# TensorE start-up: filler matmuls between the weight transposes and the wait on the projected weights

A Trainium2 kernel in raw Bass, reviewed for correctness before it was run.

## The reference

~~~python
import numpy as np
import jax
import jax.numpy as jnp
def _softmax(x, axis=-1):
    return jax.nn.softmax(x, axis=axis)
def _gelu(x):
    return jax.nn.gelu(x, approximate=True)
def _silu(x):
    return jax.nn.silu(x)
def _sigmoid(x):
    return jax.nn.sigmoid(x)
def _layernorm(x, axis=-1, eps=1e-05):
    m = jnp.mean(x, axis=axis, keepdims=True)
    v = jnp.var(x, axis=axis, keepdims=True)
    return (x - m) / jnp.sqrt(v + eps)
def _scatter_add(tgt, idx, src, axis=0):
    return tgt.at[idx].add(src)
def _segment_sum(src, seg, n):
    return jax.ops.segment_sum(src, seg, n)
kernel_name = 'mk_adaln_d1_jaxref_r8_9a4510'
def setup_inputs(seed: int=0):
    np.random.seed(seed)
    _w = jnp.asarray
    def _L0_attn_setup():
        import jax, jax.numpy as jnp
        import numpy as np
        D_MODEL = 128
        D_HEAD = 64
        EPS = 1e-06
        def _forward(x, norm_w, Wq, Wk, Wv, wi_w, wi_b, wf_w, wf_b, Wo, bo, Wout):
            B, T, d_model = x.shape
            d = Wq.shape[0]
            scale = 1.0 / jnp.sqrt(jnp.asarray(d, x.dtype))
            normed = x * jax.lax.rsqrt(jnp.mean(x * x, axis=-1, keepdims=True) + EPS) * norm_w
            q = jnp.einsum('btm,dm->btd', normed, Wq) * scale
            k = jnp.einsum('btm,dm->btd', normed, Wk) * scale
            v = jnp.einsum('btm,dm->btd', normed, Wv)
            zi = jnp.einsum('btm,m->bt', normed, wi_w[0]) + wi_b[0]
            zf = jnp.einsum('btm,m->bt', normed, wf_w[0]) + wf_b[0]
            o = jax.nn.sigmoid(jnp.einsum('btm,dm->btd', normed, Wo) + bo)
            qT = jnp.moveaxis(q, 1, 0)
            kT = jnp.moveaxis(k, 1, 0)
            vT = jnp.moveaxis(v, 1, 0)
            ziT = jnp.moveaxis(zi, 1, 0)
            zfT = jnp.moveaxis(zf, 1, 0)
            oT = jnp.moveaxis(o, 1, 0)
            C0 = jnp.zeros((B, d, d), x.dtype)
            n0 = jnp.zeros((B, d), x.dtype)
            m0 = jnp.full((B,), -jnp.inf, x.dtype)
            def step(carry, inp):
                C, n, m = carry
                q_t, k_t, v_t, zi_t, zf_t, o_t = inp
                m_t = jnp.maximum(zf_t + m, zi_t)
                i_p = jnp.exp(zi_t - m_t)
                f_p = jnp.exp(zf_t + m - m_t)
                C_t = f_p[:, None, None] * C + i_p[:, None, None] * (v_t[:, :, None] * k_t[:, None, :])
                n_t = f_p[:, None] * n + i_p[:, None] * k_t
                Cq = jnp.einsum('bij,bj->bi', C_t, q_t)
                denom = jnp.maximum(jnp.abs(jnp.sum(n_t * q_t, axis=-1, keepdims=True)), 1.0)
                h = o_t * Cq / denom
                return ((C_t, n_t, m_t), h)
            (C_f, n_f, m_f), hT = jax.lax.scan(step, (C0, n0, m0), (qT, kT, vT, ziT, zfT, oT))
            h = jnp.moveaxis(hT, 0, 1)
            out = x + jnp.einsum('btd,md->btm', h, Wout)
            return out
        key = jax.random.key(seed)
        ks = jax.random.split(key, 12)
        s = 0.02
        B, T = (8, 256)
        return {'x': jax.random.normal(ks[0], (B, T, D_MODEL), dtype=jnp.float32), 'norm_w': jnp.ones((D_MODEL,), dtype=jnp.float32), 'Wq': jax.random.normal(ks[1], (D_HEAD, D_MODEL), dtype=jnp.float32) * s, 'Wk': jax.random.normal(ks[2], (D_HEAD, D_MODEL), dtype=jnp.float32) * s, 'Wv': jax.random.normal(ks[3], (D_HEAD, D_MODEL), dtype=jnp.float32) * s, 'wi_w': jax.random.normal(ks[4], (1, D_MODEL), dtype=jnp.float32) * s, 'wi_b': jnp.zeros((1,), dtype=jnp.float32), 'wf_w': jax.random.normal(ks[5], (1, D_MODEL), dtype=jnp.float32) * s, 'wf_b': jnp.zeros((1,), dtype=jnp.float32), 'Wo': jax.random.normal(ks[6], (D_HEAD, D_MODEL), dtype=jnp.float32) * s, 'bo': jnp.zeros((D_HEAD,), dtype=jnp.float32), 'Wout': jax.random.normal(ks[7], (D_MODEL, D_HEAD), dtype=jnp.float32) * s}
    _L0_attn_in = _L0_attn_setup()
    def _L0_ffn_setup():
        import jax, jax.numpy as jnp
        import numpy as np
        HIDDEN = 128
        NUM_EXPERTS = 8
        TOP_K = 2
        B, S = (4, 128)
        key = jax.random.key(seed)
        ks = jax.random.split(key, 8)
        H, E = (HIDDEN, NUM_EXPERTS)
        sc = lambda fan_in: 1.0 / np.sqrt(fan_in)
        x = jax.random.normal(ks[0], (B, S, H), dtype=jnp.float32)
        Wr = jax.random.uniform(ks[1], (H, E), minval=-sc(H), maxval=sc(H), dtype=jnp.float32)
        br = jax.random.uniform(ks[2], (E,), minval=-sc(H), maxval=sc(H), dtype=jnp.float32)
        W1 = jax.random.uniform(ks[3], (E, H, 2 * H), minval=-sc(H), maxval=sc(H), dtype=jnp.float32)
        b1 = jax.random.uniform(ks[4], (E, 2 * H), minval=-sc(H), maxval=sc(H), dtype=jnp.float32)
        W2 = jax.random.uniform(ks[5], (E, 2 * H, H), minval=-sc(2 * H), maxval=sc(2 * H), dtype=jnp.float32)
        b2 = jax.random.uniform(ks[6], (E, H), minval=-sc(2 * H), maxval=sc(2 * H), dtype=jnp.float32)
        return {'x': x, 'Wr': Wr, 'br': br, 'W1': W1, 'b1': b1, 'W2': W2, 'b2': b2}
    _L0_ffn_in = _L0_ffn_setup()
    _L0_c = _w((lambda *s: np.random.randn(*s).astype(np.float32) * 0.05)(8, 128))
    _L0_wmod = _w((lambda *s: np.random.randn(*s).astype(np.float32) * 0.05)(128, 6 * 128) * 128 ** (-0.5))
    _d = {'L0_attn_x': _L0_attn_in['x'], 'L0_attn_norm_w': _L0_attn_in['norm_w'], 'L0_attn_Wq': _L0_attn_in['Wq'], 'L0_attn_Wk': _L0_attn_in['Wk'], 'L0_attn_Wv': _L0_attn_in['Wv'], 'L0_attn_wi_w': _L0_attn_in['wi_w'], 'L0_attn_wi_b': _L0_attn_in['wi_b'], 'L0_attn_wf_w': _L0_attn_in['wf_w'], 'L0_attn_wf_b': _L0_attn_in['wf_b'], 'L0_attn_Wo': _L0_attn_in['Wo'], 'L0_attn_bo': _L0_attn_in['bo'], 'L0_attn_Wout': _L0_attn_in['Wout'], 'L0_ffn_Wr': _L0_ffn_in['Wr'], 'L0_ffn_br': _L0_ffn_in['br'], 'L0_ffn_W1': _L0_ffn_in['W1'], 'L0_ffn_b1': _L0_ffn_in['b1'], 'L0_ffn_W2': _L0_ffn_in['W2'], 'L0_ffn_b2': _L0_ffn_in['b2'], 'L0_c': _L0_c, 'L0_wmod': _L0_wmod}
    _x0 = _d['L0_attn_x']
    _d['L0_attn_x'] = jax.random.normal(jax.random.fold_in(jax.random.key(seed), 1), (8, 512, 128), dtype=_x0.dtype)
    del _x0
    return _d
def reference(L0_attn_x, L0_attn_norm_w, L0_attn_Wq, L0_attn_Wk, L0_attn_Wv, L0_attn_wi_w, L0_attn_wi_b, L0_attn_wf_w, L0_attn_wf_b, L0_attn_Wo, L0_attn_bo, L0_attn_Wout, L0_ffn_Wr, L0_ffn_br, L0_ffn_W1, L0_ffn_b1, L0_ffn_W2, L0_ffn_b2, L0_c, L0_wmod):
    def _L0_attn_ref(x, norm_w, Wq, Wk, Wv, wi_w, wi_b, wf_w, wf_b, Wo, bo, Wout):
        import jax, jax.numpy as jnp
        import numpy as np
        D_MODEL = 128
        D_HEAD = 64
        EPS = 1e-06
        def _forward(x, norm_w, Wq, Wk, Wv, wi_w, wi_b, wf_w, wf_b, Wo, bo, Wout):
            B, T, d_model = x.shape
            d = Wq.shape[0]
            scale = 1.0 / jnp.sqrt(jnp.asarray(d, x.dtype))
            normed = x * jax.lax.rsqrt(jnp.mean(x * x, axis=-1, keepdims=True) + EPS) * norm_w
            q = jnp.einsum('btm,dm->btd', normed, Wq) * scale
            k = jnp.einsum('btm,dm->btd', normed, Wk) * scale
            v = jnp.einsum('btm,dm->btd', normed, Wv)
            zi = jnp.einsum('btm,m->bt', normed, wi_w[0]) + wi_b[0]
            zf = jnp.einsum('btm,m->bt', normed, wf_w[0]) + wf_b[0]
            o = jax.nn.sigmoid(jnp.einsum('btm,dm->btd', normed, Wo) + bo)
            qT = jnp.moveaxis(q, 1, 0)
            kT = jnp.moveaxis(k, 1, 0)
            vT = jnp.moveaxis(v, 1, 0)
            ziT = jnp.moveaxis(zi, 1, 0)
            zfT = jnp.moveaxis(zf, 1, 0)
            oT = jnp.moveaxis(o, 1, 0)
            C0 = jnp.zeros((B, d, d), x.dtype)
            n0 = jnp.zeros((B, d), x.dtype)
            m0 = jnp.full((B,), -jnp.inf, x.dtype)
            def step(carry, inp):
                C, n, m = carry
                q_t, k_t, v_t, zi_t, zf_t, o_t = inp
                m_t = jnp.maximum(zf_t + m, zi_t)
                i_p = jnp.exp(zi_t - m_t)
                f_p = jnp.exp(zf_t + m - m_t)
                C_t = f_p[:, None, None] * C + i_p[:, None, None] * (v_t[:, :, None] * k_t[:, None, :])
                n_t = f_p[:, None] * n + i_p[:, None] * k_t
                Cq = jnp.einsum('bij,bj->bi', C_t, q_t)
                denom = jnp.maximum(jnp.abs(jnp.sum(n_t * q_t, axis=-1, keepdims=True)), 1.0)
                h = o_t * Cq / denom
                return ((C_t, n_t, m_t), h)
            (C_f, n_f, m_f), hT = jax.lax.scan(step, (C0, n0, m0), (qT, kT, vT, ziT, zfT, oT))
            h = jnp.moveaxis(hT, 0, 1)
            out = x + jnp.einsum('btd,md->btm', h, Wout)
            return out
        return _forward(x, norm_w, Wq, Wk, Wv, wi_w, wi_b, wf_w, wf_b, Wo, bo, Wout)
    def _L0_ffn_ref(x, Wr, br, W1, b1, W2, b2):
        import jax, jax.numpy as jnp
        import numpy as np
        HIDDEN = 128
        NUM_EXPERTS = 8
        TOP_K = 2
        B, S = (4, 128)
        B_, S_, H = x.shape
        xf = x.reshape(-1, H)
        logits = xf @ Wr + br
        topk_w, topk_idx = jax.lax.top_k(logits, TOP_K)
        topk_w = jax.nn.softmax(topk_w, axis=-1)
        gate = jnp.sum(jax.nn.one_hot(topk_idx, NUM_EXPERTS, dtype=xf.dtype) * topk_w[..., None], axis=1)
        h = jax.nn.relu(jnp.einsum('th,ehf->etf', xf, W1) + b1[:, None, :])
        y = jnp.einsum('etf,efh->eth', h, W2) + b2[:, None, :]
        out = jnp.einsum('te,eth->th', gate, y)
        return out.reshape(B_, S_, H)
    x = L0_attn_x
    mod = (_silu(L0_c) @ L0_wmod).reshape(L0_c.shape[0], 6, 1, -1)
    sa, ca, ga, sb, cb, gb = (mod[:, 0], mod[:, 1], mod[:, 2], mod[:, 3], mod[:, 4], mod[:, 5])
    ga = (2 * (ga >= 0) - 1) * jnp.maximum(jnp.abs(ga), 0.25)
    gb = (2 * (gb >= 0) - 1) * jnp.maximum(jnp.abs(gb), 0.25)
    h = _layernorm(x, axis=-1) * (1 + ca) + sa
    x = x + ga * _L0_attn_ref(h, L0_attn_norm_w, L0_attn_Wq, L0_attn_Wk, L0_attn_Wv, L0_attn_wi_w, L0_attn_wi_b, L0_attn_wf_w, L0_attn_wf_b, L0_attn_Wo, L0_attn_bo, L0_attn_Wout)
    h = _layernorm(x, axis=-1) * (1 + cb) + sb
    x = x + gb * _L0_ffn_ref(h, L0_ffn_Wr, L0_ffn_br, L0_ffn_W1, L0_ffn_b1, L0_ffn_W2, L0_ffn_b2)
    return x
_drawn_inputs = setup_inputs
def setup_inputs(seed=0):
    import zlib
    import numpy as np
    out = dict(_drawn_inputs(seed))
    spreads = {'L0_attn_norm_w': (1.0, 0.6), 'L0_attn_bo': (0.0, 0.8)}
    factors = {'L0_attn_Wq': 8.0,
     'L0_attn_Wk': 8.0,
     'L0_attn_Wv': 8.0,
     'L0_attn_wi_w': 8.0,
     'L0_attn_wf_w': 8.0,
     'L0_attn_Wo': 8.0,
     'L0_attn_Wout': 8.0,
     'L0_ffn_br': 5.638,
     'L0_ffn_b1': 8.0,
     'L0_ffn_b2': 8.0}
    for name, (base, spread) in spreads.items():
        noise = np.random.default_rng([zlib.crc32(name.encode()), seed]).standard_normal(out[name].shape)
        drawn = base * np.exp(spread * noise) if base else spread * noise
        out[name] = jnp.asarray(drawn.astype(out[name].dtype))
    for name, factor in factors.items():
        out[name] = (out[name] * factor).astype(out[name].dtype)
    return out
~~~

## The kernel before

This version passed the check below.

Parts that the change does not touch are left out, as marked.

~~~python
import concourse.bass as bass
from concourse import mybir
from contextlib import ExitStack
def adaln_mlstm_moe_kernel(
    nc: bass.Bass,
    x_in: bass.AP,
    norm_w: bass.AP,
    Wq: bass.AP,
    Wk: bass.AP,
    Wv: bass.AP,
    wi_w: bass.AP,
    wi_b: bass.AP,
    wf_w: bass.AP,
    wf_b: bass.AP,
    Wo: bass.AP,
    bo: bass.AP,
    Wout: bass.AP,
    Wr: bass.AP,
    br: bass.AP,
    W1: bass.AP,
    b1: bass.AP,
    W2: bass.AP,
# ... lines 23 to 26 left out
):
# ... lines 28 to 30 left out
    ALU = mybir.AluOpType
    ACT = mybir.ActivationFunctionType
    P = 128
    B, T, D = x_in.shape
    DH = Wq.shape[0]
    E = Wr.shape[1]
    FF = W1.shape[2]
    NT = T // P
    NU = FF // P
    N = E * NU
    LAG = 3
    NMOD = wmod.shape[1] // D
    LN_EPS, RMS_EPS = 1e-5, 1e-6
    SCALE = float(DH) ** -0.5
    FAR = 1e30
    NZ = DH + 2
    NVO = NZ + DH
    NS = DH + 1
    LO = 32
    GK = LO + E
    R_C, R_B1, R_WI, R_WF, R_NORM, R_END = 0, B, B + E * NU, B + E * NU + 1, B + E * NU + 2, B + E * NU + 3
    WIDTH = [T - P * j for j in range(NT)]
    START = [sum(WIDTH[:j]) for j in range(NT)]
    NW = sum(WIDTH)
    CONSTS = 8 + E
    POOL_STEPS = (1, 8, 9, 10, 11, 12, 13, 14, 15)
    LAST_STEPS = (1, 4, 6, 8, 10, 12)
    ctx = ExitStack()
    with ctx:
        def sb(name, shape, dt=fp32):
            return ctx.enter_context(nc.sbuf_tensor(name, shape, dt))
        def sem(name):
            return ctx.enter_context(nc.semaphore(name))
# ... lines 64 to 151 left out
        bank = [ctx.enter_context(nc.psum_tensor(f"bank{k}", [P, 512], fp32)) for k in range(8)]
# ... lines 153 to 164 left out
        s_x_rest = sem("s_x_rest")
        s_const = sem("s_const")
        s_pool = sem("s_pool")
        s_colsT = sem("s_colsT")
# ... lines 169 to 267 left out
        def wait_apart(eng, of, value):
            value = eng.to_reg(value)
            eng.wait_ge(s_const, CONSTS)
            eng.wait_ge(of, value)
        def pool_steps(live):
# ... lines 273 to 308 left out
        def _(pool):
# ... lines 310 to 314 left out
            g.memset(far[:, :], 0.0).then_inc(s_pool, 1)
            g.memset(minus_half[:, :], -0.5).then_inc(s_const, 1)
            g.memset(qz[0:DH, :].bitcast(fp32), 0.0).then_inc(s_const, 1)
            pool.wait_ge(s_pool, 3)
            g.affine_select(out=ident[:, :], in_=ident[:, :], compare_op=ALU.not_equal, fill=1.0, base=0,
                            pattern=[[-1, P]], channel_multiplier=1).then_inc(s_const, 1)
            g.memset(ones[:, :], 1.0).then_inc(s_const, 1)
            g.memset(mean_col[:, :], 1.0 / D).then_inc(s_const, 1)
            g.memset(neg_row[:, :], -3e38).then_inc(s_const, 1)
            for e in range(E):
                g.memset(iota_e[:, e:e + 1], float(e)).then_inc(s_const, 1)
            g.affine_select(out=tri[:, :], in_=tri[:, :], compare_op=ALU.is_ge, fill=0.0, base=0,
                            pattern=[[1, P]], channel_multiplier=-1).then_inc(s_const, 1)
            g.affine_select(out=far[:, :], in_=far[:, :], compare_op=ALU.is_ge, fill=FAR, base=0,
                            pattern=[[1, P]], channel_multiplier=-1).then_inc(s_const, 1)
            pool.wait_ge(s_const, CONSTS)
            def norm(k, b, first=False):
                wait_apart(pool, s_mv[k], b + 1)
# ... lines 333 to 459 left out
        def _(dve):
# ... lines 461 to 501 left out
            v.tensor_tensor(mods[:, 5, :], sign_g[:, 1, :], mag_g[:, 1, :], ALU.mult).then_inc(s_dve0, 1)
            dve.wait_ge(s_const, CONSTS)
            def row_diag():
                dve.wait_ge(s_dve0, 3)
                v.tensor_tensor(diag_ga[:, :, :], ident[:, :].unsqueeze(1).to_broadcast([P, B, D]),
                                bcast(mods[:, 2, :], D), ALU.mult).then_inc(s_diag, 1)
            def row_weights():
                dve.wait_ge(s_gab, 2)
                for n in range(2):
                    v.scalar_tensor_tensor(wout_ga[:, 4 * n:4 * n + 4, :],
                                           bank[n][0:DH, :].rearrange("p (b d) -> p b d", b=4), 0.5,
                                           woutT[:, :].unsqueeze(1).to_broadcast([DH, 4, D]),
                                           ALU.mult, ALU.mult).then_inc(s_wga, 1)
            def b2_parts():
                dve.wait_ge(s_sel0, 3)
                v.tensor_copy(sel_r[:, :, :], sel).then_inc(s_sel, 1)
                v.memset(b2_hi[:, :].bitcast(fp32), 0.0)
                v.memset(b2_lo[:, :].bitcast(fp32), 0.0).then_inc(s_b2z, 1)
                dve.wait_ge(s_b2z, 1)
                dve.wait_ge(s_b2, 32)
                v.tensor_copy(b2_hi[0:E, :], b2_raw[0:E, :])
                v.tensor_copy(b2_hi[LO:LO + E, :], b2_raw[LO:LO + E, :]).then_inc(s_b2h, 1)
                dve.wait_ge(s_b2h, 1)
                v.tensor_tensor(b2_lo[0:E, :], b2_raw[0:E, :], b2_hi[0:E, :].bitcast(fp32), ALU.subtract).then_inc(s_b2l, 1)
            def scores_times_weights(m, j):
                src = (bC[:, 0:T], bA[:, 0:WIDTH[1]], bC[:, 0:WIDTH[2]], bA[:, WIDTH[1]:T])[j]
                dve.wait_ge(s_E, m * NT + (1, 2, 4, 3)[j])
                dve.wait_ge(s_S, m * NT + (1, 3, 4, 3)[j])
                w = ew[:, START[j]:START[j] + WIDTH[j]]
                v.tensor_tensor(w, w, src, ALU.mult).then_inc(s_P, 1)
            def body(b, end, start, ahead, live, first=False):
                m1, m2 = b + 1, b + 2
                def middle(t):
                    if end:
                        if t == 3:
                            dve.wait_ge(s_den, m1 * 2 + 2)
                            v.reciprocal(rden[:, :], den[:, :]).then_inc(s_rd, 1)
                        if t == 6:
                            wait_apart(dve, s_x1, m1 + 1)
                            norm_stats(1, m1)
                        if t == 11:
                            dve.wait_ge(s_lgp, m1 + 1)
                            v.tensor_tensor(lg[:, :, :], bC[:, 0:NT * E].rearrange("p (j e) -> p j e", j=NT),
                                            br_bc[:, :].unsqueeze(1).to_broadcast([P, NT, E]), ALU.add).then_inc(s_lg, 1)
                        if t == 12:
                            dve.wait_ge(s_mx, m1 + 1)
                            v.tensor_tensor(top_d[:, :], mx[:, :, 1], mx[:, :, 0], ALU.subtract).then_inc(s_td, 1)
                            for j in range(NT):
                                last = v.max_index(ix[:, j, :], mx[:, j, :], lg[:, j, :])
                            last.then_inc(s_ix, 1)
                        if t == 13:
                            dve.wait_ge(s_te, m1 + 1)
                            v.tensor_scalar(top_s[:, :], top_e2[:, :], 1.0, None, ALU.add).then_inc(s_ts, 1)
                            dve.wait_ge(s_ix, m1 + 1)
                            v.tensor_tensor(gate_a[:, :, :], iota_b, ix[:, :, 0:1].to_broadcast([P, NT, E]), ALU.is_equal)
                            v.tensor_tensor(gate_b[:, :, :], iota_b, ix[:, :, 1:2].to_broadcast([P, NT, E]), ALU.is_equal)
                    if start:
                        if t == 7:
                            dve.wait_ge(s_qkT, m2 + 1)
                            v.tensor_tensor(kk[0:DH, :], bB[DH:2 * DH, :], kk[DH:2 * DH, :].bitcast(fp32), ALU.subtract)
                            v.tensor_tensor(qq[DH:2 * DH, :], bB[0:DH, :], qq[0:DH, :].bitcast(fp32), ALU.subtract).then_inc(s_kqlo, 1)
                        if t == 8:
                            v.tensor_copy(qz[DH:2 * DH, :], qq[0:DH, :]).then_inc(s_qz, 1)
                        if t == 9:
                            dve.wait_ge(s_rms, m2 + 1)
                            v.tensor_tensor(rms2[:, :], rms[:, :], rms[:, :], ALU.mult).then_inc(s_rms2, 1)
                            v.reciprocal(rms_inv[:, :], rms[:, :])
                            v.tensor_copy(vs[:, :, DH], rms[:, :])
                    if ahead and t == 4:
                        norm_stats(0, b + 3)
                def after(t):
                    if end:
                        if t == 3:
                            dve.wait_ge(s_rd, m1 + 1)
                            v.tensor_tensor(hh[:, :, :], uh[:, :, :], bcast(rden[:, :], DH), ALU.mult).then_inc(s_hh, 1)
                        if t == 5:
                            dve.wait_ge(s_x1p, m1 + 1)
                            v.tensor_tensor(row(x_all, m1), row(x_all, m1), bC[:, :], ALU.add).then_inc(s_x1, 1)
                        if t == 6:
                            norm_aggr(1, m1)
                        if t == 11:
                            wait_apart(dve, s_lg, m1 + 1)
                            for j in range(NT):
                                last = v.max(mx[:, j, :], lg[:, j, :])
                            last.then_inc(s_mx, 1)
                        if t == 13:
                            dve.wait_ge(s_ts, m1 + 1)
                            v.reciprocal(top_g[:, 0, :], top_s[:, :]).then_inc(s_g1, 1)
                    if end and t == 13:
                        dve.wait_ge(s_g1, m1 + 1)
                        v.tensor_tensor(top_g[:, 1, :], top_g[:, 0, :], top_e2[:, :], ALU.mult).then_inc(s_g2, 1)
                        v.tensor_tensor(gate_a[:, :, :], gate_a[:, :, :], bcast(top_g[:, 0, :], E), ALU.mult)
                        dve.wait_ge(s_g2, m1 + 1)
                        v.tensor_tensor(gate_b[:, :, :], gate_b[:, :, :], bcast(top_g[:, 1, :], E), ALU.mult).then_inc(s_gab2, 1)
                        dve.wait_ge(s_gab2, m1 + 1)
                        v.tensor_tensor(gates[:, :, :], gate_a[:, :, :], gate_b[:, :, :], ALU.add).then_inc(s_gates, 1)
                    if start:
                        if t == 7:
                            dve.wait_ge(s_ms, m2 + 1)
                            v.tensor_scalar(ms_eps[:, :], bA[:, 0:NT], RMS_EPS, None, ALU.add).then_inc(s_mse, 1)
                        if t == 9:
                            dve.wait_ge(s_vz, m2 + 1)
                            for j in range(NT):
                                last = v.scalar_tensor_tensor(zo[:, j, :], vzo(j, NZ, NVO), rms[:, j:j + 1],
                                                              bo_bc[:, :], ALU.mult, ALU.add)
                            last.then_inc(s_zo, 1)
                            dve.wait_ge(s_vz, m2 + 1)
                            for j in range(NT):
                                last = v.scalar_tensor_tensor(zg[:, j, :], vzo(j, DH, NZ), rms[:, j:j + 1],
                                                              zb_bc[:, :], ALU.mult, ALU.add)
                            last.then_inc(s_z, 1)
                            wait_apart(dve, s_z, m2 + 1)
                            v.tensor_tensor_scan(zp[:, :], ones[:, 0:NT - 1], zg[:, 0:NT - 1, 1], 0.0, ALU.mult, ALU.add).then_inc(s_zp, 1)
                            dve.wait_ge(s_rms2, m2 + 1)
                            for h in range(2):
                                last = v.tensor_tensor(vs[:, 2 * h:2 * h + 2, 0:DH], vz[h][:, :, 0:DH],
                                                       bcast(rms2[:, 2 * h:2 * h + 2], DH), ALU.mult)
                            last.then_inc(s_v, 1)
                        if t == 11:
                            dve.wait_ge(s_F, m2 + 1)
                            v.tensor_tensor(a_col[:, :], zg[:, :, 0], bA[:, F0:F0 + NT], ALU.subtract).then_inc(s_a, 1)
                        if t == 12:
                            dve.wait_ge(s_aT, m2 + 1)
                            v.tensor_tensor_scan(m_row[0:1, :], bA[0:1, :], neg_row[0:1, :], -3e38, ALU.max, ALU.max).then_inc(s_M, 1)
                        if t == 13:
                            dve.wait_ge(s_Mb, m2 + 1)
                            v.tensor_tensor(mb[:, :, :], bB[:, :].rearrange("p (j t) -> p j t", j=NT),
                                            far[:, :].unsqueeze(1).to_broadcast([P, NT, P]), ALU.add).then_inc(s_mask, 1)
                        if t in (14, 15):
                            scores_times_weights(m2, t - 14)
                        if t == 16:
                            scores_times_weights(m2, 3)
                            scores_times_weights(m2, 2)
                    if ahead and t == 4:
                        if first:
                            dve.wait_ge(s_xn[0], 1)
                        norm_aggr(0, b + 3)
                for t in range(LAG, N + LAG):
                    if live(t):
                        n, k = t % N, t % 4
                        dve.wait_ge(s_gb, b * E + (t // NU + 1))
                        dve.wait_ge(s_hid, b * N + (t + 1))
                        v.tensor_tensor(hg[k][:, :], hid[k][:, :], gate_bank[n // NU % 2][:, :], ALU.mult).then_inc(s_hg, 1)
                    if t == N - 1 and end:
                        dve.wait_ge(s_ghi, m1 + 1)
                        v.tensor_tensor(row(gateT, m1)[LO:LO + E, :], gate_bank[0][0:E, :],
                                        row(gateT, m1)[0:E, :].bitcast(fp32), ALU.subtract).then_inc(s_glo, 1)
                    middle(t)
                    if live(t - 1) and (t - 1) % N not in pool_steps(live):
                        k = (t - 1) % 4
                        dve.wait_ge(s_hghi, b * N + t)
                        v.tensor_tensor(hg_lo[k][:, :], hg[k][:, :], hg_hi[k][:, :].bitcast(fp32), ALU.subtract).then_inc(s_lo_dve, 1)
                    after(t)
                    if first and t == 6:
                        row_diag()
                    if first and t == 17:
                        row_weights()
                    if first and t == 10:
                        b2_parts()
                if start:
                    dve.wait_ge(s_pv, m2 + 1)
                    v.tensor_tensor(den[:, :], pv[:, :, DH], rms_inv[:, :], ALU.max).then_inc(s_den, 1)
                    dve.wait_ge(s_th, m2 + 1)
                    v.scalar_tensor_tensor(uh[:, :, :], th[:, :, :], 1.0, pv[:, :, 0:DH], ALU.add, ALU.mult)
                    dve.wait_ge(s_den, m2 * 2 + 1)
                    v.scalar_tensor_tensor(den[:, :], pv[:, :, DH], -1.0, den[:, :], ALU.mult, ALU.max).then_inc(s_den, 1)
                if live(N - 1):
                    dve.wait_ge(s_yT, b + 1)
                    v.tensor_tensor(row(x_all, b), row(x_all, b), bC[:, :], ALU.add).then_inc(s_o, 1)
            F0 = 8
            pv = bA[:, 0:NT * NS].rearrange("p (j n) -> p j n", j=NT)
            vz = [k[:, 0:2 * NVO].rearrange("p (j n) -> p j n", j=2) for k in (bA, bB)]
            iota_b = iota_e[:, :].unsqueeze(1).to_broadcast([P, NT, E])
            dve.wait_ge(s_bc, 80)
            dve.wait_ge(s_x_row1, 16)
            body(-2, False, True, True, lambda n: False, first=True)
            dve.wait_ge(s_x_rest, 16)
            body(-1, True, True, True, lambda n: n >= N)
            with dve.Fori(0, B - 3) as b:
                body(b, True, True, True, lambda n: True)
            last_turns(body)
        @block.tensor
        def _(pe):
            t_ = nc.tensor
            def keep_busy(n):
                for _ in range(n):
                    t_.matmul(bank[3][:, 0:P], ident[:, :], ones[:, :], start=True, stop=True)
            pe.wait_ge(s_const, 3)
            pe.wait_ge(s_small, 80)
            t_.transpose(bank[0][:, 0:R_END], small_rows[:, :], ident[0:R_END, 0:R_END]).then_inc(s_colsT, 1)
            pe.wait_ge(s_silu, 1)
            pe.wait_ge(s_wmod, 16)
            for m in range(NMOD):
                last = t_.matmul(bank[4][:, m * B:(m + 1) * B], wmod_sb[:, m * D:(m + 1) * D], silu_c[:, :], start=True, stop=True)
            last.then_inc(s_mod, 1)
            pe.wait_ge(s_wqko, 48)
            pe.wait_ge(s_wvo, 32)
            t_.transpose(bank[1][:, 0:2 * DH], qk_raw[:, :], ident[:, :])
            t_.transpose(bank[2][:, 0:2 * DH], vo_raw[:, :], ident[:, :])
            t_.transpose(bank[3][0:DH, 0:D], wout_raw[:, :], ident[:, :]).then_inc(s_wT, 1)
            pe.wait_ge(s_proj, 1)
            pe.wait_ge(s_const, CONSTS)
            def row_weights(n):
                pe.wait_ge(s_diag, 1)
                t_.matmul(bank[n][:, :], ones[:, :], diag_ga[:, 4 * n:4 * n + 4, :].rearrange("p b d -> p (b d)"),
                          start=True, stop=True).then_inc(s_gab, 1)
            def scores(j, dst):
                t_.matmul(dst, kk[:, j * P:(j + 1) * P], qq[:, j * P:T], start=True, stop=False)
                t_.matmul(dst, kk[:, j * P:(j + 1) * P], qz[:, j * P:T], start=False, stop=True).then_inc(s_S, 1)
            def chain(b, end, start, t):
                m1, m2 = b + 1, b + 2
                if end:
                    if t == 4:
                        pe.wait_ge(s_hga, m1 + 1)
                        pe.wait_ge(s_rd, m1 + 1)
                        for j in range(NT):
                            t_.matmul(bC[:, j * P:(j + 1) * P], h_ga[:, j * P:(j + 1) * P], ident[:, :], start=j == 0, stop=False,
                                      is_transpose=True, skip_group_check=True)
                        wait_apart(pe, s_hh, m1 + 1)
                        for j in range(NT):
                            last = t_.transpose(bB[0:DH, j * P:(j + 1) * P], hh[:, j, :], ident[:, :])
                        last.then_inc(s_hhT, 1)
                    if t == 5:
                        wait_apart(pe, s_hhc, m1 + 1)
                        wg = wout_ga[:, :, :].rearrange("p b d -> p (b d)")[:, bass.ds(m1 * D, D)]
                        for j in range(NT):
                            last = t_.matmul(bC[:, j * P:(j + 1) * P], hhT[:, j * P:(j + 1) * P], wg, start=False, stop=j == NT - 1,
                                             skip_group_check=True)
                        last.then_inc(s_x1p, 1)
                if start:
                    if t == 4:
                        pe.wait_ge(s_xn[0], m2 + 1)
                        if end:
                            pe.wait_ge(s_den, m1 * 2 + 2)
                        for j in range(NT):
                            last = t_.transpose(bA[:, j * P:(j + 1) * P], xn[0][:, j, :], ident[:, :])
                        last.then_inc(s_xT, 1)
                    if t == 6:
                        pe.wait_ge(s_hT, m2 + 1)
                        t_.matmul(bB[:, :], wqk[:, :], hT[:, :], start=True, stop=True).then_inc(s_qk, 1)
                    if t == 7:
                        pe.wait_ge(s_sq, m2 + 1)
                        for j in range(NT):
                            last = t_.matmul(bA[:, j:j + 1], sq[:, j * P:(j + 1) * P], mean_col[:, :], start=True, stop=True)
                        last.then_inc(s_ms, 1)
                if end:
                    if t == 9:
                        pe.wait_ge(s_xn[1], m1 + 1)
                        for j in range(NT):
                            last = t_.transpose(bC[:, j * P:(j + 1) * P], xn[1][:, j, :], ident[:, :])
                        last.then_inc(s_x2T, 1)
                if start:
                    if t == 11:
                        pe.wait_ge(s_v, m2 + 1)
                        pe.wait_ge(s_z, m2 + 1)
                        pe.wait_ge(s_zo, m2 + 1)
                        F = bA[:, F0:F0 + NT]
                        t_.matmul(F, tri[:, :], zg[:, :, 1], start=True, stop=False, skip_group_check=True)
                        pe.wait_ge(s_zp, m2 + 1)
                        t_.matmul(F[:, 1:NT], ones[:, :], zp[:, :], start=False, stop=True, skip_group_check=True).then_inc(s_F, 1)
                    if t == 12:
                        pe.wait_ge(s_a, m2 + 1)
                        for j in range(NT):
                            last = t_.transpose(bA[0:1, j * P:(j + 1) * P], a_col[:, j:j + 1], ident[:, :])
                        last.then_inc(s_aT, 1)
                        if end:
                            pe.wait_ge(s_lg, m1 + 1)
                        pe.wait_ge(s_qz, m2 + 1)
                        scores(0, bC[:, 0:T])
                    if t == 13:
                        pe.wait_ge(s_zo, m2 + 1)
                        pe.wait_ge(s_M, m2 + 1)
                        t_.matmul(bB[:, :], ones[0:1, :], m_row[0:1, :], start=True, stop=True).then_inc(s_Mb, 1)
                    if t == 14:
                        scores(1, bA[:, 0:WIDTH[1]])
                        scores(3, bA[:, WIDTH[1]:T])
                    if t == 16:
                        wait_apart(pe, s_P, m2 * NT + 1)
                        scores(2, bC[:, 0:WIDTH[2]])
                    if t == 18:
                        pe.wait_ge(s_P, m2 * NT + NT)
                        for q in range(NT):
                            for j in range(q + 1):
                                o = START[j] + (q - j) * P
                                last = t_.matmul(bA[:, q * NS:(q + 1) * NS], ew[:, o:o + P], vs[:, j, :], start=j == 0, stop=j == q)
                        last.then_inc(s_pv, 1)
            def body(b, end, start, ahead, live, first=False, opening=False):
                for t in range(LAG, N + LAG):
                    if first and t > 3 or opening and t < N - 1:
                        keep_busy(2)
                    if opening and t == 5:
                        pe.wait_ge(s_wga, 2)
                    if live(t):
                        n = t % N
                        e, u = divmod(n, NU)
                        own = b if t < N else b + 1
                        if opening and t == N:
                            pe.wait_ge(s_wlo, 2)
                            pe.wait_ge(s_h2lo, 1)
                        if t == N and not opening:
                            wait_apart(pe, s_h2lo, own + 1)
                        if not (opening and t < N + 2):
                            pe.wait_ge(s_hid, b * N + (t - 1))
                        w_hi, w_lo = (w[:, e, u * P:(u + 1) * P] for w in (w1_hi, w1_lo))
                        hx, hl, dst = row(h2_hi, own), row(h2_lo, own), up_bank[n % 2][:, :]
                        t_.matmul(dst, w_hi, hx, start=True, stop=False)
                        t_.matmul(dst, w_lo, hx, start=False, stop=False)
                        t_.matmul(dst, w_hi, hl, start=False, stop=True).then_inc(s_up, 1)
                    if t == (N - 2 if opening else N - 1) and end:
                        pe.wait_ge(s_gates, b + 2)
                        if live(N - 1):
                            wait_apart(pe, s_hg, b * N + (N - 2))
                        for k in range(NT):
                            last = t_.transpose(gate_bank[0][0:E, k * P:(k + 1) * P], gates[:, k, :], ident[:, :])
                        last.then_inc(s_gT, 1)
                    if live(t - LAG):
                        n, k = (t - LAG) % N, (t - LAG) % 4
                        e, u = divmod(n, NU)
                        w_hi, w_lo = w2_hi[:, e, u, :], w2_lo[:, e, u, :]
                        pe.wait_ge(s_hghi, b * N + (n + 1))
                        t_.matmul(y_bank[:, :], w_hi, hg_hi[k][:, :], start=n == 0, stop=False)
                        t_.matmul(y_bank[:, :], w_lo, hg_hi[k][:, :], start=False, stop=False)
                        if n == 0:
                            t_.matmul(y_bank[:, :], b2_hi[:, :], row(gateT, b), start=False, stop=False)
                            t_.matmul(y_bank[:, :], b2_lo[:, :], row(gateT, b), start=False, stop=False)
                        if n in pool_steps(live):
                            pe.wait_ge(s_lo_pool, b * los(N - 1, True) + los(n, True, pool_steps(live)))
                        else:
                            pe.wait_ge(s_lo_dve, b * los(N - 1, False) + los(n, False, pool_steps(live)))
                        t_.matmul(y_bank[:, :], w_hi, hg_lo[k][:, :], start=False, stop=n == N - 1).then_inc(s_dn, 1)
                    if live(t) and t % NU == 0:
                        own, e = (b, t // NU) if t < N else (b + 1, t // NU - E)
                        if t == N:
                            wait_apart(pe, s_glo, own + 1)
                        elif not (opening and t < N + 3):
                            wait_apart(pe, s_hg, b * N + (t - 2))
                        t_.matmul(gate_bank[e % 2][:, :], sel_r[:, e, :], row(gateT, own), start=True, stop=True).then_inc(s_gb, 1)
                    if t == 9 and start:
                        wait_apart(pe, s_kqlo, b + 3)
                        pe.wait_ge(s_mse, b + 3)
                        for j in range(NT):
                            last = t_.matmul(vzo(j, 0, NVO), hT[:, j * P:(j + 1) * P], wvzo[:, :], start=True, stop=True)
                        last.then_inc(s_vz, 1)
                    if t == 11 and end:
                        pe.wait_ge(s_h2hi, b + 2)
                        for j in range(NT):
                            last = t_.matmul(bC[:, j * E:(j + 1) * E], h2T[:, j * P:(j + 1) * P], wr_sb[:, :], start=True, stop=True)
                        last.then_inc(s_lgp, 1)
                    chain(b, end, start, t)
                    if first and t in (8, 10):
                        row_weights((t - 8) // 2)
                if live(N - 1):
                    pe.wait_ge(s_ysb, b + 1)
                    for k in range(NT):
                        last = t_.transpose(bC[:, k * P:(k + 1) * P], y_sb[:, k * P:(k + 1) * P], ident[:, :])
                    last.then_inc(s_yT, 1)
            F0 = 8
            body(-2, False, True, True, lambda n: False, first=True)
            pe.wait_ge(s_bc, 80)
            pe.wait_ge(s_sel, 2)
            pe.wait_ge(s_b2l, 1)
            body(-1, True, True, True, lambda n: n >= N, opening=True)
            with pe.Fori(0, B - 3) as b:
                body(b, True, True, True, lambda n: True)
            last_turns(body)
_INS = ["L0_attn_x", "L0_attn_norm_w", "L0_attn_Wq", "L0_attn_Wk", "L0_attn_Wv", "L0_attn_wi_w", "L0_attn_wi_b",
        "L0_attn_wf_w", "L0_attn_wf_b", "L0_attn_Wo", "L0_attn_bo", "L0_attn_Wout", "L0_ffn_Wr", "L0_ffn_br",
        "L0_ffn_W1", "L0_ffn_b1", "L0_ffn_W2", "L0_ffn_b2", "L0_c", "L0_wmod"]
def kernel(**inputs):
    import numpy as _np
    import concourse.bacc as _bacc
    from concourse import mybir as _mybir
    from concourse.bass_utils import run_bass_kernel_spmd as _run
    nc = _bacc.Bacc("TRN2", target_bir_lowering=False, num_devices=1)
    arrays, args = {}, []
    for name in _INS:
        a = _np.ascontiguousarray(inputs[name])
        arrays[f"in_{name}_dram"] = a
        args.append(nc.dram_tensor(f"in_{name}_dram", a.shape, _mybir.dt.from_np(a.dtype), kind="ExternalInput").ap())
    shape = inputs["L0_attn_x"].shape
    args.append(nc.dram_tensor("out_0_dram", shape, _mybir.dt.float32, kind="ExternalOutput").ap())
    adaln_mlstm_moe_kernel(nc, *args)
    r = _run(nc, [arrays], core_ids=[0])
    return r.results[0]["out_0_dram"]
~~~

## The change

During the prologue TensorE transposes the raw projection weights into PSUM and then idles until the other engines have prepared them. The change fills that gap with two filler matmuls from `keep_busy`, so the PE array sees activity earlier and its clock gate may open sooner. A wait for the full constant count goes in front, so that `ident` and `ones` are written before the filler reads them. The filler's product is not used.

~~~diff
--- before.py
+++ after.py
@@ -698,8 +698,10 @@
             pe.wait_ge(s_wvo, 32)
             t_.transpose(bank[1][:, 0:2 * DH], qk_raw[:, :], ident[:, :])
             t_.transpose(bank[2][:, 0:2 * DH], vo_raw[:, :], ident[:, :])
             t_.transpose(bank[3][0:DH, 0:D], wout_raw[:, :], ident[:, :]).then_inc(s_wT, 1)
+            pe.wait_ge(s_const, CONSTS)
+            keep_busy(2)
             pe.wait_ge(s_proj, 1)
             pe.wait_ge(s_const, CONSTS)
             def row_weights(n):
                 pe.wait_ge(s_diag, 1)
~~~

## The check

The check is the build for the chip, then a run in the instruction-level simulator with its race detector on. The run must end, and the outputs must be finite and agree with the reference within bounds. The ways it can end:

A. it passes
B. a data race: two accesses to the same memory (SBUF, PSUM or DRAM) that nothing orders, a PSUM bank conflict among them
C. a semaphore race: a wait that different increments can meet, or an increment or clear that is not ordered with a wait and can change what the wait sees
D. deadlock or hang: instructions wait on each other for ever, whether the build finds the cycle, the simulator stops, or the run times out
E. NaN or inf turns up in an output or on the way
F. wrong values: finite, but they differ from the reference by more than the check allows
G. a read of memory that was never written or still holds another tile's data, or an access out of bounds
H. the build refuses the kernel: no space, an operand or instruction that the hardware rules do not allow, or a check of the builder such as low-precision accumulation
I. the chip stops the program with an error

## The review, before the run

The change adds a wait and two matmuls to the TensorE prologue, between the transposes that signal `s_wT` and `pe.wait_ge(s_proj, 1)`.

**Filler operands.** `keep_busy` reads `ident` and `ones`. Pool increments `s_const` for `minus_half`, `qz`, `ident`, `ones`, `mean_col`, `neg_row`, E `iota_e` columns, `tri` and `far`. That is 8 + E, which equals `CONSTS`. The added `pe.wait_ge(s_const, CONSTS)` therefore covers both operands, so no unwritten read occurs.

**Filler shape and flags.** The call is `t_.matmul(bank[3][:, 0:P], ident[:, :], ones[:, :], start=True, stop=True)`. The same call already builds and runs in `body(-2, ..., first=True)`. It writes 128 fp32 columns, inside one bank. Nothing new arises for the builder.

**Semaphores and deadlock.** The added wait depends only on Pool's constant section. The visible Pool code there waits on `s_pool` and on nothing from TensorE. The same wait followed immediately in the old code. The filler increments nothing, so every later count is unchanged. No hang or semaphore race follows.

**Filler destination.** This place deserves the least trust. The instruction just before the added lines is `t_.transpose(bank[3][0:DH, 0:D], wout_raw[:, :], ident[:, :]).then_inc(s_wT, 1)`. It puts the transposed output weight in bank 3, partitions 0 to 63, columns 0 to 127.

The filler writes bank 3, partitions 0 to 127, columns 0 to 127. It covers every byte of that result.

The result must be read out of PSUM. `row_weights` on VectorE uses `woutT[:, :]` in SBUF, and this transpose is the evident source. The evacuating copy lies in omitted lines, but it has to run on VectorE or ScalarE and can start only once `s_wT` has been raised. PE-to-PE order is fine, because the transpose precedes the filler on the same queue. What is needed is an edge from the copy back to TensorE before the filler.

- `s_const` is raised only by Pool's constant setup. None of those increments follows a read of bank 3, so the added wait gives no such edge.
- `s_proj` is the evident return signal from the engines that consume the transposed weights. TensorE waits for it only after the filler.
- The earlier waits `s_silu`, `s_wmod`, `s_wqko` and `s_wvo` all precede the transpose. They cannot cover a read that comes after it.

The copy is thus released by the transpose's completion, while the filler only follows the transpose on TensorE's queue behind the `s_const` wait, and nothing orders the copy and the filler. In the old code the first `keep_busy` stood inside `body(-2)` at t > 3, after `pe.wait_ge(s_proj, 1)`. The move crosses exactly the wait that protected bank 3.

**Timing.** The filler can start right behind the transpose if the constants are ready, as they probably are after the weight DMAs. The reader still has to see `s_wT` and start its copy. The copies for banks 1 and 2 may come first and delay the bank 3 read further. Even a lucky order leaves the pair unordered, which a race detector reports.

On hardware, the Trainium skill's PSUM page says a TensorE write beside another engine's read of the same bank and quadrant raises a collision, whatever the address. Here the bytes overlap as well.

**Numerics.** `ident.T @ ones` is all ones. If the filler wins, `woutT` becomes ones, and `wout_ga` and the whole attention residual are wrong but finite. The detector should report before the outputs are compared.

**Other banks.** Banks 1, 2 and 4 are not touched by the filler. Bank 0, with the transposed small rows, is not touched either.

Chances: A 3%, B 92%, C 0.5%, D 0.5%, E 0.5%, F 2.5%, G 0.5%, H 0.5%, I 0%.

Forecast: B

## The result

The version failed with a data race.

~~~text
PsumBankConflict: PSUM bank conflict (core 0): DVE READ(bank3) and the earlier PE WRITE(bank3) both use PSUM bank 3, partitions 0-31, and nothing orders them: the earlier instruction is PE instruction #12 and engine DVE is only synchronized with PE instructions through #10. Two engines may not access one 2048-byte PSUM bank within the same 32-partition quadrant at the same time, reads included and whether or not their bytes overlap (here partitions 0-127 on PE and 0-63 on DVE): the bank is one single-ported RAM per partition and the hardware does not arbitrate. On trn2 the NEFF runs to completion and NRT reports TRAINIUM_NC_ERROR_TYPE_PSUM_COLLISION (NRT_EXEC_COMPLETED_WITH_ERR, code 1004), a colliding read can return corrupted data and a colliding Activation or DVE write is mostly dropped; measured for every pairing of a PE write, an Activation read or write and a DVE read or write in one block, clean across quadrants and across banks. Order the two with a semaphore wait, or put them on different banks. (neuron-cc's scheduler fences such pairs, in a pass concourse does not run; Tile serializes the accesses to each PSUM bank.)
Prior Instruction I-1804 :  PE Matmult out=[dt.float32@bank3_set:[[512, 128], [1, 128]]] in=[dt.float32@ones_set:[[128, 128], [1, 128]], dt.float32@ident_set:[[128, 128], [1, 128]]] start_tensor_calc=True stop_tensor_calc=True tile_size=(128, 128) tile_position=(0, 0) 
Current Instruction I-887 : DVE TensorCopy out=[dt.float32@woutT_set:[[128, 64], [1, 128]]] in=[dt.float32@bank3_set:[[512, 64], [1, 128]]]  update:S[s_proj]++1
~~~

## The repair

A later version passed the same check. Against the failing version:

~~~diff
--- before.py
+++ after.py
@@ -693,20 +693,18 @@
             pe.wait_ge(s_wmod, 16)
             for m in range(NMOD):
                 last = t_.matmul(bank[4][:, m * B:(m + 1) * B], wmod_sb[:, m * D:(m + 1) * D], silu_c[:, :], start=True, stop=True)
             last.then_inc(s_mod, 1)
             pe.wait_ge(s_wqko, 48)
             pe.wait_ge(s_wvo, 32)
             t_.transpose(bank[1][:, 0:2 * DH], qk_raw[:, :], ident[:, :])
             t_.transpose(bank[2][:, 0:2 * DH], vo_raw[:, :], ident[:, :])
             t_.transpose(bank[3][0:DH, 0:D], wout_raw[:, :], ident[:, :]).then_inc(s_wT, 1)
-            pe.wait_ge(s_const, CONSTS)
-            keep_busy(2)
             pe.wait_ge(s_proj, 1)
             pe.wait_ge(s_const, CONSTS)
             def row_weights(n):
                 pe.wait_ge(s_diag, 1)
                 t_.matmul(bank[n][:, :], ones[:, :], diag_ga[:, 4 * n:4 * n + 4, :].rearrange("p b d -> p (b d)"),
                           start=True, stop=True).then_inc(s_gab, 1)
             def scores(j, dst):
                 t_.matmul(dst, kk[:, j * P:(j + 1) * P], qq[:, j * P:T], start=True, stop=False)
                 t_.matmul(dst, kk[:, j * P:(j + 1) * P], qz[:, j * P:T], start=False, stop=True).then_inc(s_S, 1)
@@ -783,19 +781,19 @@
                     if t == 18:
                         pe.wait_ge(s_P, m2 * NT + NT)
                         for q in range(NT):
                             for j in range(q + 1):
                                 o = START[j] + (q - j) * P
                                 last = t_.matmul(bA[:, q * NS:(q + 1) * NS], ew[:, o:o + P], vs[:, j, :], start=j == 0, stop=j == q)
                         last.then_inc(s_pv, 1)
             def body(b, end, start, ahead, live, first=False, opening=False):
                 for t in range(LAG, N + LAG):
-                    if first and t > 3 or opening and t < N - 1:
+                    if first and t > 4 or opening and t < N - 1:
                         keep_busy(2)
                     if opening and t == 5:
                         pe.wait_ge(s_wga, 2)
                     if live(t):
                         n = t % N
                         e, u = divmod(n, NU)
                         own = b if t < N else b + 1
                         if opening and t == N:
                             pe.wait_ge(s_wlo, 2)
~~~

## Which parts matter

Each of these was run through the same check:

- only the part of the repair at lines 702 to 703 (from `pe.wait_ge(s_const, CONSTS)`) of the failing version: passed the check
- only the part of the repair at lines 792 to 792 (from `if first and t > 3 or opening and t < N - 1:`) of the failing version: failed with a data race, as before

## Why

The fault is the pair of lines added after the output weight's transpose:

`pe.wait_ge(s_const, CONSTS)`
`keep_busy(2)`

`keep_busy` always writes `bank[3][:, 0:P]`. The instruction just before it, `t_.transpose(bank[3][0:DH, 0:D], wout_raw[:, :], ident[:, :]).then_inc(s_wT, 1)`, has left a live result in that bank. Its reader is the VectorE copy the tool prints: 64 partitions by 128 columns of `bank3_set`, written to `woutT_set`, with `update:S[s_proj]++1`. That copy is in lines left out above, but the message identifies it.

The tool's instruction numbers fit a count of the TensorE code. There is one transpose of `small_rows`. Then come NMOD = 768 / 128 = 6 matmuls into `bank[4]`, and three weight transposes. That makes ten, so #10 is the `bank[3]` transpose that raises `s_wT`. The fillers are #11 and #12. VectorE is "only synchronized with PE instructions through #10": it knows the transpose is done and knows nothing of the fillers. The earlier party in the message is #12, the second filler, and its operands are `ones_set` and `ident_set`.

The other direction is open too. The copy reports that it has finished through `s_proj`. TensorE waits for it in `pe.wait_ge(s_proj, 1)`, which stands after the fillers. The added wait on `s_const` follows only Pool's constant writes, so it protects the filler's inputs and not its destination. Before the change, the first `keep_busy` came inside `body(-2, ...)`, after the `s_proj` wait.

In the reported order the filler write came before the copy's read. The product of `ident` and `ones` is all ones and covers every byte of the transposed weight, so in that order the copy has ones to read instead of the weight. No output was compared, so the numerical effect was not observed.

The first part of the repair removes the two added lines, and run alone it passed. This is a cure: no TensorE write to bank 3 remains between the transpose and the wait on `s_proj`. Of the two lines, `keep_busy(2)` is the one that writes. Keeping the added `s_const` wait without the filler was not run.

The second part, `first and t > 4` in place of `first and t > 3`, drops the filler from trip t = 4 of the first body. That trip lies after the `s_proj` wait. Run alone, this part failed with the same race, so it has nothing to do with the fault.

A filler could be tried with its call directly below `pe.wait_ge(s_proj, 1)`, or with a destination bank that holds no result still to be read and that no other engine is accessing. Neither was run. The lines shown do not settle which bank would be free, nor whether an early filler would gain any time.

## On a chip

It can do harm on a chip: the Trainium skill's PSUM page says a TensorE write at the same time as another engine's read of one bank and quadrant ends the run with status 1004 and mostly gives the reader wrong data. By the code, a filler that lands wholly before the copy also replaces the transposed weight with ones, with no collision needed. No chip run is shown.

## The review in hindsight

The review was right, and the deciding step was its search for an edge from the reader of bank 3 back to TensorE. It found that `s_const` "gives no such edge" and that "TensorE waits for it only after the filler" in the case of `s_proj`.

The copy's engine and its link to `s_proj` lay in omitted lines. The review inferred the copy from `woutT[:, :]`, narrowed its engine to VectorE or ScalarE, and took `s_proj` for the return signal because TensorE waits on it next. The tool's `update:S[s_proj]++1` on a DVE `TensorCopy` into `woutT_set` settled the engine as VectorE and confirmed the link to `s_proj`.

It also noted that the detector would report the pair whichever side came first, and ranked wrong values below the race for that reason. No real flaw shows.

## What to carry to other kernels

A filler matmul whose product is thrown away still writes a PSUM bank, so check its destination as carefully as its operands. When such a call moves earlier, list every wait it crosses and find which of them reported that the bank's last reader had finished. A wait that makes the inputs ready does not by itself show that the output bank is free. The rule holds per bank and 32-partition quadrant, so choosing other columns in the same bank and quadrants does not remove the conflict.
